# A change to a kernel

A Trainium2 kernel in raw Bass. Each change is traced through the code before it is run; then its result is given, and at the end why.

## The inputs

The reference program's inputs, by name, type and shape:

~~~text
x: float32 [16, 128, 256]
ctx_2048: float32 [16, 128, 256]
_lenS2: int32 [16]
mask_BxS2_bk0: bool [16, 128]
g_xattn: float32 [4]
g_ffn: float32 [4]
L0_ffn_w_gate_up: float32 [1408, 256]
L0_ffn_w_down: float32 [256, 704]
L1_xattn_decay: float32 []
L1_xattn_W_in: float32 [256, 256]
L1_xattn_b_in: float32 [256]
L1_xattn_W_out: float32 [256, 256]
L1_xattn_b_out: float32 [256]
L1_xattn_gamma: float32 [256]
L1_xattn_beta: float32 [256]
L1_ffn_factors: float32 [8, 256, 256]
L1_ffn_bias: float32 [256]
L2_ffn_gate_w: float32 [8, 256]
L2_ffn_w1: float32 [8, 128, 256]
L2_ffn_w2: float32 [8, 256, 128]
L2_ffn_w3: float32 [8, 128, 256]
L2_ffn_sw1: float32 [128, 256]
L2_ffn_sw2: float32 [256, 128]
L2_ffn_sw3: float32 [128, 256]
L3_xattn_w_q: float32 [256, 256]
L3_xattn_b_q: float32 [256]
L3_xattn_w_k: float32 [256, 256]
L3_xattn_b_k: float32 [256]
L3_xattn_w_v: float32 [256, 256]
L3_xattn_b_v: float32 [256]
L3_xattn_w_k_img: float32 [256, 256]
L3_xattn_b_k_img: float32 [256]
L3_xattn_w_v_img: float32 [256, 256]
L3_xattn_b_v_img: float32 [256]
L3_xattn_w_o: float32 [256, 256]
L3_xattn_b_o: float32 [256]
L3_xattn_g_q: float32 [256]
L3_xattn_g_k: float32 [256]
L3_xattn_g_k_img: float32 [256]
L3_ffn_Wr: float32 [256, 7]
L3_ffn_br: float32 [7]
L3_ffn_gate_bias: float32 [7]
L3_ffn_Wup: float32 [7, 256, 256]
L3_ffn_bup: float32 [7, 256]
L3_ffn_Wgate: float32 [7, 256, 256]
L3_ffn_bgate: float32 [7, 256]
L3_ffn_Wdown: float32 [7, 256, 256]
L3_ffn_bdown: float32 [7, 256]
L3_ffn_Wsu: float32 [256, 256]
L3_ffn_bsu: float32 [256]
L3_ffn_Wsg: float32 [256, 256]
L3_ffn_bsg: float32 [256]
L3_ffn_Wsd: float32 [256, 256]
L3_ffn_bsd: float32 [256]
~~~

## The kernel

This version passes the check below. Parts that the changes do not touch are left out, as marked.

~~~python
from contextlib import ExitStack
import numpy as np
import concourse.bass as bass
from concourse import mybir
F32 = mybir.dt.float32
BF16 = mybir.dt.bfloat16
U32 = mybir.dt.uint32
I32 = mybir.dt.int32
U8 = mybir.dt.uint8
ALU = mybir.AluOpType
ACT = mybir.ActivationFunctionType
AX = mybir.AxisListType
P = 128
NT = 16
D = 256
H = 16
HD = D // H
HV = 32
NC = 2
KR = 4
I0 = 704
HB = I0 // 2
E2 = 8
HID = 128
E3 = 7
N2 = (2 * NT * P - E2) // P + E2
N3 = (2 * NT * P - E3) // P + E3
# ... lines 28 to 34 stand in the diff
NG = NT // GT
GN = GT * P
MAGIC = 1.5 * 2.0 ** 23
NEG = -1.0e30
QMAX = 127.0
LN_EPS = 1e-5
RMS_EPS = 1e-6
N_BIAS = 5 * D
SHARED = {
    "m2.up": ("qf.gu", NT), "m3.up": ("qf.gu", 2 * NT + N2),
    "m2.silu": ("qf.silu", NT), "m3.silu": ("qf.silu", 2 * NT + N2),
    "m2.h": ("moe.h", 0), "m3.h": ("moe.h", NT + N2),
    "m2.turn": ("qf.htr", NT), "m3.turn": ("qf.htr", 2 * NT + N2),
    "m2.ht": ("qf.hout", NT), "m3.ht": ("qf.hout", 2 * NT + N2),
    "m2.down": ("qf.down", NT), "m3.down": ("qf.down", 2 * NT + N2),
    "m2.added": ("qf.y", NT), "m3.added": ("qf.y", 2 * NT), "m3.sum": ("mem.y", 0),
    "s2.tr": ("qf.xtr", NT), "s3.tr": ("qf.xtr", NT + N2),
    "s2.x": ("qf.xout", NT), "s3.x": ("qf.xout", NT + N2),
    "s2.y": ("qf.g", NT), "s3.y": ("qf.g", NT + N2),
    "s2.dest": ("qf.u", NT), "s3.dest": ("qf.u", NT + N2),
    "wp.mm": ("qf.hrs", NT), "wp.out": ("resid1", NT), "mixed": ("qf.hround", NT),
    "out3.bias": ("ln.sub", NT),
    "qkv.mm": ("kv.mm", NT), "qkv.out": ("kv.out", NT), "qkv.sq": ("kv.sq", NT), "qkv.sum": ("kv.tr", NT),
    "qkv.mean": ("kv.mean", NT), "qkv.rms": ("kv.rms", NT), "ln.nmr": ("kv.scaled", NT),
    "rt2.m": ("mask.add", 1), "rt3.m": ("mask.add", 2 + NG),
    "rt2.read": ("mask.valid", 1), "rt3.read": ("mask.valid", 2 + NG),
    "rt2.eid": ("mem.s3", 1), "rt3.eid": ("mem.s3", 3),
    "rt2.pos": ("tg", 1), "rt3.pos": ("tg", 1 + NG),
    "rt2.pre": ("dec.sel", 1), "rt3.pre": ("dec.sel", 2 + NG),
    "sent2.id": ("ones", 1), "sent3.id": ("ones", 1 + 2 * NG),
}
def loads(n, r, s):
    return 16 * len([i for i in range(n) if i % r == s])
def work3(i):
    if i < NS3:
        return i, None
    if i < NS3 + N3:
        return None, i - NS3
    return (i - N3 if i < NT + N3 else None), None
def wait(eng, sem, value):
    if isinstance(value, int) and value <= 0:
        return
    eng.wait_ge(sem, value)
def carry(eng, count):
    eng.sem_inc(count, 1)
def tile_pairs(eng, body, peel=1):
    for i in range(peel):
        body(2 * i, i == 0, False)
    with eng.Fori(peel, NT // 2 - 1) as i:
        body(2 * i, False, False)
    body(NT - 2, False, True)
def build(nc, a, out):
    with ExitStack() as ctx:
        def sb(name, shape, dt=F32):
            return ctx.enter_context(nc.sbuf_tensor(name, shape, dt))
        made = {}
        def sem(name):
            name = SHARED.get(name, (name, 0))[0]
            if name not in made:
                made[name] = ctx.enter_context(nc.semaphore(name))
            return made[name]
        def upto(eng, name, value):
            eng.wait_ge(sem(name), SHARED[name][1] + value)
        with ExitStack() as before:
            def sb1(name, shape):
                return before.enter_context(nc.sbuf_tensor(name, shape, F32))
            ctx_rows = sb1("ctx_rows", [P, NT, D])
            mid = sb1("mid", [P, 3840])
            ctx_cols = sb1("ctx_cols", [P, NT, 2, P])
            xt_all = sb1("xt_all", [P, 2, NT * P])
            w2d = sb1("w2d", [P, E2 + 1, D])
            late = sb1("late", [P, 4 * (E2 + 1) * HID])
            work = sb1("work", [P, 6176])
        sb("gap", [P, 4096 + 3840 + 4096 + 4096 + 2304 + 4608 + 6176])
        x = sb("x", [P, NT, D])
        xn = sb("xn", [P, 2, D])
        xt = sb("xt", [P, 2, 2, P])
        st6 = sb("st6", [P, 2, 6])
        mv = sb("mv", [P, NT, 2])
        var_eps = sb("var_eps", [P, 2])
# ... lines 115 to 246 left out
        blkf3 = part(wf, 320, N3)
        blk3 = part(wf, 360, N3, I32)
# ... lines 249 to 251 left out
        below3 = by_tile(part(wf, 768, N3 * E3), E3)
        eidf3 = part(wf, 1040, N3)
        eid3 = part(wf, 1080, N3, I32)
# ... lines 255 to 342 left out
        def _(sp):
# ... lines 344 to 467 left out
            for i in range(N3):
# ... lines 469 to 473 left out
            for r in range(4):
                sp.wait_ge(sem(f"back{r}"), loads(N2, 4, r) + loads(N3, 4, r))
            upto(sp, "m3.up", NS3 + N3)
            yr3 = y_rows3.rearrange("(k t p) d -> p k t d", k=2, p=P)
            for g in range(NG):
                for k in range(2):
                    if g == NG - 1 and k:
                        upto(sp, "m3.up", NT + N3)
                    sp.dma_start(yc[:, k, 4 * g:4 * g + 4, :], yr3[:, k, 4 * g:4 * g + 4, :]).then_inc(sem(f"load.x{g}"), 16)
            for g in range(NG):
                upto(sp, "mixed", 8 * (g + 1))
                sp.dma_start(outr[:, 4 * g:4 * g + 4, :], x[:, 4 * g:4 * g + 4, :]).then_inc(sem("stored"), 16)
            sp.wait_ge(sem("stored"), 16 * NG)
        @block.gpsimd
        def _(pool):
# ... lines 489 to 508 left out
            def send(L, xs, rows, pos):
# ... lines 510 to 529 left out
                for g in range(1, NG):
                    first(g)
                    second(g - 1)
                second(NG - 1)
# ... lines 534 to 704 left out
            send_back(3, N3, xd3, y3, y_rows3, dest3)
        @block.scalar
        def _(act):
# ... lines 708 to 870 left out
            score(NG - 1)
# ... lines 872 to 934 left out
            for i in range(NT + N3 + 2):
# ... lines 936 to 939 left out
                if s is not None:
                    upto(act, "s3.tr", s + 1)
                    if s >= 2:
                        upto(act, "m3.up", NS3 + s - 1)
                    act.activation(xt[:, s % 2], bank(6 + s % 2, D).rearrange("p (j n) -> p j n", j=2), ACT.Copy
                                   ).then_inc(sem("s3.x"), 1)
                if i < NT + N3:
                    upto(act, "m3.sum", i + 1)
                    act.activation(s3[:, i % 2, D:2 * D], s3[:, i % 2, D:2 * D], ACT.Silu).then_inc(sem("m3.silu"), 1)
                if 1 <= i <= NT + N3:
# ... lines 950 to 955 left out
        def _(dve):
# ... lines 957 to 1298 left out
            def choose(L, E, g, s, rt, cnt, m, oh, run, red):
# ... lines 1300 to 1308 left out
                if g < NG - 1:
# ... lines 1310 to 1321 left out
            def owners(L, E, n, ntile, below, eidf, eid, blkf, blk):
                def each(v):
                    return v.unsqueeze(1).to_broadcast([P, n, E])
                upto(dve, f"rt{L}.pre", NG + 1)
                dve.tensor_scalar(ntile[:, 0, 0:E], bank(7, E), 1.0 / P, 63.5 / P, ALU.mult, ALU.add).then_inc(sem(f"rt{L}.read"), 1)
                upto(dve, f"rt{L}.read", NG + 1)
# ... lines 1328 to 1354 left out
            for g in range(NG):
# ... lines 1356 to 1411 left out
            upto(dve, "m2.down", NT + N2)
            seq(dve.tensor_copy(run3[:, 0], e16[:, 0:E3]))
            dve.wait_ge(sem("load.w2"), 16 * 5)
            brb = br3[:, 0:1, :].to_broadcast([P, 4, E3])
            gbb = br3[:, 1:2, :].to_broadcast([P, 4, E3])
            def choose_last(g):
                q = slice(4 * g, 4 * g + 4)
                dve.wait_ge(sem("main7"), 4 * g + 4)
                dve.tensor_tensor(lg3[:, q, :], bank(LB3[g], 4 * E3).rearrange("p (t e) -> p t e", t=4), brb, ALU.add
                                  ).then_inc(sem("rt3.gate"), 1)
                dve.wait_ge(sem("rt3.gate"), g + 1)
                seq(dve.tensor_tensor(p3[:, q, :], lg3[:, q, :], gbb, ALU.add))
                choose(3, E3, g, p3[:, q, :], rt3, cnt3, m3, oh3, run3, red3)
            attention(3)
            def sums(i, e):
                upto(dve, "m3.up", i + 1)
                dve.tensor_tensor(s3[:, i % 2], bank(i % 2), b_up[:, e], ALU.add).then_inc(sem("m3.sum"), 1)
            def hidden(i):
                upto(dve, "m3.silu", i + 1)
                if i >= 2:
                    upto(dve, "m3.turn", i - 1)
                dve.tensor_tensor(h3[:, i % 2], s3[:, i % 2, 0:D], s3[:, i % 2, D:2 * D], ALU.mult).then_inc(sem("m3.h"), 1)
            def out_slot(s, e):
                upto(dve, "m3.down", NS3 + s + 1)
                if s >= 4:
                    dve.wait_ge(sem(f"back{s % 4}"), loads(N2, 4, s % 4) + 16 * (s // 4))
                dve.tensor_tensor(y3[:, s % 4], bank(4 + (NS3 + s) % 2, D), b_dn[:, e], ALU.add).then_inc(sem("s3.y"), 1)
            def add_shared(t, i):
                upto(dve, "m3.down", i + 1)
                dve.scalar_tensor_tensor(x[:, t, :], bank(4 + i % 2, D), tg[:, 7:8], x[:, t, :], ALU.mult, ALU.add
                                         ).then_inc(sem("m3.added"), 1)
            place(3, E3, 0, oh3, prod3, posf3, pos3)
            norm_rows(7, xs3, 12, NT)
            for g in range(1, NG):
                choose_last(g)
                place(3, E3, g, oh3, prod3, posf3, pos3)
            dve.wait_ge(sem("b3.shared"), 32)
            def shared_step(i):
                sums(i, E3)
                hidden(i)
            shared_step(0)
            shared_step(1)
            owners(3, E3, N3, ntile3, below3, eidf3, eid3, blkf3, blk3)
            shared_step(2)
            seq(dve.tensor_scalar(b_dn_gated, b_dn[:, E3], tg[:, 7:8], None, ALU.mult))
            seq(dve.tensor_tensor(p3[:, :, :], cnt3, offset[:, 1:2, 1:8].to_broadcast([P, NT, E3]), ALU.is_le))
            seq(dve.tensor_tensor(z3[:, :, :], lg3[:, :, :], p3[:, :, :], ALU.mult))
            seq(dve.tensor_scalar(p3[:, :, :], p3[:, :, :], -1.0, -NEG, ALU.add, ALU.mult))
            seq(dve.tensor_tensor(z3[:, :, :], z3[:, :, :], p3[:, :, :], ALU.add))
            seq(dve.tensor_reduce(mx3[:, 0], z3[:, :, :], AX.X, ALU.max))
            dve.tensor_tensor(z3[:, :, :], z3[:, :, :], mx3[:, 0].unsqueeze(2).to_broadcast([P, NT, E3]), ALU.subtract
                              ).then_inc(sem("rt3.sub"), 1)
            def returned(g):
                dve.wait_ge(sem(f"load.x{g}"), 16 + 32)
                for k in range(2):
                    for t in range(4 * g, 4 * g + 4):
                        upto(dve, "m3.added", t + 1)
                        if k:
                            upto(dve, "mixed", 8 * g + t - 4 * g + 1)
                        dve.scalar_tensor_tensor(x[:, t, :], yc[:, k, t, :], wk[k][:, t:t + 1], x[:, t, :], ALU.mult, ALU.add
                                                 ).then_inc(sem("mixed"), 1)
            expert = {}
            for i in range(NT + N3 + 2):
                s = work3(i + 1)[1]
                if s is not None:
                    if s == 0:
                        dve.wait_ge(sem("b3.load"), 32)
                        upto(dve, "rt3.eid", 1)
                    expert[i + 1] = dve.value_load(eid3[0:1, s:s + 1], min_val=0, max_val=E3 - 1)
                if 3 <= i < NT + N3:
                    sums(i, expert.get(i, E3))
                if i >= 2:
                    t, s = work3(i - 2)
                    if s is not None:
                        out_slot(s, expert[i - 2])
                    else:
                        if t % 4 == 0 or t == NS3:
                            xg = x[:, t:min(NT if t >= NS3 else NS3, t + 4 - t % 4), :]
                            n = xg.shape[1]
                            seq(dve.tensor_tensor(xg, xg, b_dn_gated.unsqueeze(1).to_broadcast([P, n, D]), ALU.add))
                        add_shared(t, i - 2)
                if 3 <= i < NT + N3:
                    hidden(i)
                if i == NT + N3 - 2:
                    returned(0)
                if i == 10:
                    dve.wait_ge(sem("rt3.exp"), 1)
                    seq(dve.tensor_reduce(mx3[:, 1], z3[:, :, :], AX.X, ALU.add))
                    seq(dve.reciprocal(mx3[:, 0], mx3[:, 1]))
                    seq(dve.tensor_scalar(mx3[:, 1], mx3[:, 0], tg[:, 7:8], None, ALU.mult))
                    seq(dve.tensor_tensor(p3[:, :, :], z3[:, :, :], mx3[:, 1].unsqueeze(2).to_broadcast([P, NT, E3]), ALU.mult))
                    for k in range(2):
                        seq(dve.tensor_tensor(wprod3[k], oh3[:, k], p3[:, :, :], ALU.mult))
                        seq(dve.tensor_reduce(wk[k], wprod3[k], AX.X, ALU.add))
            for g in range(1, NG):
                returned(g)
        @block.tensor
        def _(pe):
            mm = pe.matmul
            def front(L, t, u, guard):
                pe.wait_ge(sem("xn"), NT * L + t + 1)
                if isinstance(t, int) and t < 2:
                    guard(u)
                else:
                    pe.wait_ge(sem("front.out"), FRONT[L] + t - 1)
                for j in range(2):
                    op = pe.transpose(ps[:, TP + u, j * P:(j + 1) * P], xn[:, u, j * P:(j + 1) * P], ident[:, :])
                op.then_inc(sem("front.tr"), 1)
            pe.wait_ge(sem("load.const"), 16 * 11)
            for t in range(NT):
                pe.wait_ge(sem("xn"), t + 1)
                if t >= 8:
                    pe.wait_ge(sem("front.out"), t - 7)
                for j in range(2):
                    op = pe.transpose(ps[:, t % 8, j * P:(j + 1) * P], xn0[:, t, j * P:(j + 1) * P], ident[:, :])
                op.then_inc(sem("front.tr"), 1)
            def attention(A, last_sums=None):
                t0n = 0 if A == 0 else NT
                n0 = NC * t0n
                kz = kz0 if A == 0 else kz3
                def scores(t, c, u):
                    if c == 0:
                        pe.wait_ge(sem(f"att.k{t % KR}"), 8 * 16 * ((t0n + t) // KR + 1))
                    wait(pe, sem("att.subbed"), n0 + NC * t + c - 1)
                    if A == 0:
                        for b in range(2):
                            mm(bank(2 * c + b).rearrange("p (h k) -> p h k", h=4), ident_bf[:, :],
                               causal_bf[:, :].unsqueeze(1).to_broadcast([P, 4, P]), start=True, stop=False)
                    for b in range(2):
                        op = mm(bank(2 * c + b), cols(xt_all, t)[64 * b:64 * b + 64, c, :],
                                kz[64 * b:64 * b + 64, t % KR, c, :, :].rearrange("p h k -> p (h k)"),
                                start=(A != 0), stop=True, tile_position=(64 * b, 0))
                    op.then_inc(sem("att.scored"), 1)
                def turn(t, c, u):
                    pe.wait_ge(sem("att.exped"), n0 + NC * t + c + 1)
                    wait(pe, sem("att.evac"), n0 + NC * t + c)
                    for k in range(8):
                        op = pe.transpose(ps[:, 4 + k // 4, (k % 4) * P:(k % 4 + 1) * P], probs[:, u, c, k * P:(k + 1) * P],
                                          ident[:, :])
                    op.then_inc(sem("att.tr"), 1)
                def values(t, c, u):
                    pe.wait_ge(sem("att.evac"), n0 + NC * t + c + 1)
                    if c == 0:
                        pe.wait_ge(sem("att.staged"), t0n + t + 1)
                        wait(pe, sem("att.cols"), t0n + t)
                    for k in range(8):
                        b, g = k // 4, k % 4
                        op = mm(ps[32 * g:32 * g + HV, 6, (2 * c + b) * P:(2 * c + b + 1) * P], vaug[:, u, 8 * c + k, :],
                                probs_t[:, b, g * P:(g + 1) * P], start=True, stop=True, tile_position=(0, 32 * g))
                    op.then_inc(sem("att.pv"), 1)
                def turn_rows(t):
                    pe.wait_ge(sem("att.cols"), t0n + t + 1)
                    if A == 0:
                        wait(pe, sem("att.normed"), t)
                    else:
                        wait(pe, sem("resid6"), t)
                    for b in range(4):
                        op = pe.transpose(ps[:, 7, b * P:(b + 1) * P], o_cols[:, b * P:(b + 1) * P], ident[:, :])
                    op.then_inc(sem("att.rows"), 1)
                def turn_out(t, u):
                    pe.wait_ge(sem("att.normed"), NT + t + 1)
                    for j in range(2):
                        op = pe.transpose(ps[:, 7, j * P:(j + 1) * P], o_n[:, u, j * P:(j + 1) * P], ident[:, :])
                    op.then_inc(sem("out3.tr"), 1)
                def project_out(t):
                    pe.wait_ge(sem("out3.out"), t + 1)
                    for j in range(2):
                        op = mm(bank(7, 2 * D, D), o_t[:, j, :], w3o[:, j, :], start=(j == 0), stop=(j == 1))
                    op.then_inc(sem("out3.proj"), 1)
                scores(0, 0, 0)
                if A == 3:
                    last_sums()
                scores(0, 1, 0)
                for t in range(NT):
                    u = t % 2
                    if A == 3 and t == 0:
                        upto(pe, "qkv.mean", 1)
                    if t + 1 < NT:
# ... lines 1590 to 1781 left out
            def totals(L, E, run):
                upto(pe, f"rt{L}.m", NG + 1)
                mm(bank(7, E), ones_all, run[:, NG], start=True, stop=True).then_inc(sem(f"rt{L}.pre"), 1)
# ... lines 1785 to 1804 left out
            def fuse(e):
                pe.wait_ge(sem(f"load.st{e % 4}"), 16 * (e // 4 + 1))
                if e == 0:
                    upto(pe, "rt2.read", NG + 1)
# ... lines 1809 to 1864 left out
            for i in range(NT + N2 + 2):
# ... lines 1866 to 1879 left out
                if i == 1:
                    slots(2, E2, NG - 1, m2, run2)
# ... lines 1882 to 1886 left out
                if 1 <= i <= NT + N2:
                    if i == 1:
                        pe.wait_ge(sem("rt2.sig"), NG)
# ... lines 1890 to 1965 left out
            for i in range(NT + N3 + 2):
                t, s = work3(i)
                after = work3(i + 1)[1]
                if after is not None:
                    if after == 0:
                        upto(pe, "rt3.read", NG + 1)
# ... lines 1972 to 1980 left out
                if i == 1:
                    slots(3, E3, NG - 1, m3, run3)
# ... lines 1983 to 1987 left out
                if i == 1:
                    pe.wait_ge(sem("rt3.gate"), NG)
                if i >= 2:
                    down3(i - 2, expert[i - 2])
                if 1 <= i <= NT + N3:
# ... lines 1993 to 2071 left out
~~~

## The check

Each version is built for the chip and then run in the instruction-level simulator with its race detector on. The run must end, and the outputs must be finite and agree with the reference within bounds. A version can fail by a data race, a semaphore race, a deadlock, NaN or inf, wrong values, a read of memory that it has not written, or a refusal by the build. The simulator fills memory that was never written with NaN and refuses most reads of bytes that still belong to an earlier tile. The race detector takes semaphore waits and drains, with what follows from them, as order. Queue order serves between TensorE's matmuls and transposes, except in the row-tile case below; on another engine it does not order a compute instruction's write after an earlier compute instruction's read, whatever the distance. It also counts as data races, when nothing orders them, two engines on one PSUM bank and 32-partition quadrant, reads included; two matmuls from different row tiles of one tiling mode into one bank and quadrant; and two Pool instructions in which different Q7 cores both read or both write the same 16 partitions, the cores being counted from each operand's start partition. A wait on an engine's compute instruction covers its earlier compute instructions. Most reads of SBUF or PSUM bytes last written under another tensor's name are refused, padding included.

## Change 1, to the kernel above

~~~diff
--- before.py
+++ after.py
@@ -28,7 +28,7 @@
 NB2 = NT * E2 + 7
 NB3 = NT * E3 + 7
 RING = 6
-NS3 = 12
+NS3 = 16
 XW = D + 2
 PAD = 8192.0
 GT = 4
~~~

### Trace

1. The diff has one hunk: `NS3 = 12` becomes `NS3 = 16`. It touches `work3`, the SP wait on `m3.up` at `NS3 + N3`, ACT's `upto(act, "m3.up", NS3 + s - 1)`, `out_slot`'s `m3.down` target and bank `4 + (NS3 + s) % 2`, the bias test `t == NS3`, and any left-out line that uses NS3. No buffer or semaphore is added.

2. Constants: `N3 = (4096 - 7) // 128 + 7` = 31 + 7 = 38, so NT + N3 = 54. With NS3 at 12, items 0..11 are shared tiles, 12..49 are slots 0..37, and 50..53 are shared tiles 12..15. With NS3 at 16, items 0..15 are shared tiles and 16..53 are slots 0..37. The third branch `i - N3 if i < NT + N3` is never taken; i = 54 and 55 give (None, None).

3. Are the loop edges sound? At i = 15, `work3(16)[1]` is 0, so `expert[16]` is loaded after `rt3.eid`. `owners` ran before the loop. At i = 55, `work3(53)` is (None, 37) and `out_slot` runs with `expert[53]`, loaded at i = 52. No item is missed and no key is absent.

4. Is the bias added once per tile? Groups now start at t = 0, 4, 8, 12. At t = 12, `t >= NS3` is false, so the slice ends at min(16, 16) = 16 and n = 4. `t == NS3` would need t = 16, which never arises. Each tile gets the bias once, before its `add_shared`, with `seq` used on the write. This closes.

5. Do PSUM banks and down counts still match? Slot s is item 16 + s. `out_slot` waits for `m3.down` at 16 + s + 1 and reads bank 4 + (16 + s) % 2, while `add_shared` uses 4 + i % 2; the parity agrees. ACT, for slot s ≥ 2, waits for `m3.up` at 16 + s - 1, which is item 16 + s - 2, the previous user of `xt[:, s % 2]`. This closes. The PE bodies of the item loop are partly left out.

6. Does the return path still precede its consumer? The DVE line is `if i == NT + N3 - 2: returned(0)`, so at i = 52, a position that did not move. `returned(0)` starts with `dve.wait_ge(sem("load.x0"), 16 + 32)`. The 32 comes from the two SP loads of `yc` for g = 0, k = 0 and 1; the printed SP code issues them only after four waits, `sp.wait_ge(sem(f"back{r}"), loads(N2, 4, r) + loads(N3, 4, r))`, and then `m3.up` at NS3 + N3 = 54.

7. What do the `back` waits need? For r = 1, `loads(38, 4, 1)` counts slots 1, 5, ..., 37, ten slots, or 160, beyond the N2 part. `out_slot` for s ≥ 4 waits for `loads(N2, ...) + 16 * (s // 4)`, which shows one increment of 16 per returned slot on `back{s % 4}`. The full value therefore needs slot 37 sent from `y3[:, 1]`. The body of `send_back` is left out, but its data for slot 37 is written only by `out_slot(37, ...)`, which increments `s3.y`.

8. Where is that write on the DVE queue? `out_slot` for slot s runs at i = 16 + s + 2: slot 0 at 18, slot 17 at 35, slot 34 at 52, slot 35 at 53, slot 36 at 54, slot 37 at 55. At i = 52 the order is `sums(52)`, `out_slot(34)`, `hidden(52)`, then `returned(0)`. Slots 35, 36 and 37 lie behind that wait on the same engine.

9. Does the old value settle the count? With NS3 = 12, slot 37 was item 49 and its `out_slot` ran at i = 51, one trip before `returned(0)`; items 50 and 51 in the last two trips were shared tiles 12..15's tail. That slack of one trip is what the trip number 52 relied on; the change moves slot 37 four trips later.

10. Could another supply fill the count? `load.x0` has 16 from an earlier load and 32 from these two, as `16 + 32` says. `m3.up` at 54 is not the blocker: `sums(52)` is already issued, so item 53's up product may go ahead. The blocker is `back`: r = 3 wants slot 35, r = 0 slot 36 and r = 1 slot 37. The Trainium skill's architecture page gives each engine one instruction stream of its own, meeting the others only through semaphores, so nothing past the DVE wait can run early.

11. Weighing: the cycle is DVE `returned(0)` → SP `yc` loads → `back` counts → Pool's return of slots 35..37 → `s3.y` from DVE behind the wait. It holds on every schedule. No earlier race appears in the printed lines, since banks, parities and bias groups close. The forecast is that all engines stop near trip 52 of the last loop.

Verdict before the run: it deadlocks (chance of passing: 2 in 100).

### Result

The version deadlocked.

~~~text
DeadlockException: Deadlock detected!
simulate(): machine quiescent with 6 timeline(s) still parked — deadlock:
  Core 0: DVE waits for SP, SP waits for PL, PL waits for DVE.
  The program has branches, so an instruction said to be still to come may never run.
  Core 0: DVE is stuck at I-9420 (EventSemaphore, just before kernel.py:1471): load.x0 (Sem100) is 16 and must be >= 48. SP I-1731 (DMACopy, kernel.py:482) would add 16, but comes 2 instructions after I-1729, where SP is stuck; 1 more instruction would add to it.
  Core 0: SP is stuck at I-1729 (EventSemaphore, just before kernel.py:482): back0 (Sem161) is 304 and must be >= 320. PL I-3385 (DMACopy, kernel.py:551) would add 16, but comes 4 instructions after I-3379, where PL is stuck.
  Core 0: PL is stuck at I-3379 (RegisterMove, just before kernel.py:551): qf.g (Sem199) is 90 and must be >= 91. DVE I-9450 (TensorTensor, kernel.py:1438) would add 1, but comes 17 instructions after I-9420, where DVE is stuck; 2 more instructions would add to it.
  Core 0: PE is stuck at I-16750 (EventSemaphore, just before kernel.py:1963): qf.hout (Sem211) is 123 and must be >= 124. ACT I-5589 (Activation, kernel.py:953) would add 1, but comes 2 instructions after I-5586, where ACT is stuck; 1 more instruction would add to it.
  Core 0: ACT is stuck at I-5586 (Activation, kernel.py:948): mem.y (Sem227) is 53 and must be >= 54. DVE I-9441 (TensorTensor, kernel.py:1428) would add 1, but comes 14 instructions after I-9420, where DVE is stuck.
~~~

## Trying a fix

Steps 6 to 8 found it: DVE wants `load.x0` at 48 and has 16, SP wants `back0` at 320 and has 304, Pool wants `qf.g` at 91 and has 90. Slots 35 to 37 stand behind `returned(0)`, which must follow `out_slot` of slot 37, at trip NS3 + N3 + 1.

~~~diff
--- before.py
+++ after.py
@@ -1493,5 +1493,5 @@
                 if 3 <= i < NT + N3:
                     hidden(i)
-                if i == NT + N3 - 2:
+                if i == NS3 + N3 + 1:
                     returned(0)
                 if i == 10:
~~~

At i = 55, the last trip, `out_slot` for slot 37 comes before `returned(0)`. All 38 slots can then go back, `m3.up` reaches 54, and the `yc` loads raise `load.x0` to 48. The order of `mixed` stays the same. The remaining risk is a race of the `yc` loads with bytes whose layout is left out; the `back` waits now cover the last item, so this weighs little. Chance of passing: 88 in 100.

The patched version passed the check.

The run confirms that calling `returned(0)` on trip 55, after `out_slot` of slot 37, cures the fault. `NS3 = 16` is kept, and the patched version was not run on a chip. The call gives up any overlap of the first returned group with later trips, since 55 is the last. The forecast took the layout under `yc` as unknown, and the pass shows no race there.

## Why change 1 failed

The rule is that an engine has an instruction stream of its own and meets the others only through semaphores, as the Trainium skill's architecture page has it, and that nothing behind a blocked wait on DVE can run early. Before the change `out_slot` of the last slot ran on trip 51, ahead of `returned(0)` on trip 52, and the fixed trip number was safe only as long as that order held. The change moves that `out_slot` to trip 55, behind the wait that needs it. The skill's page on hangs lists unsatisfiable waits as a cause, so a chip would hang too (not run).

The trace in hindsight. The forecast was right. Step 8 decided it, with steps 6, 7 and 10 closing the cycle. Step 9 is false in "items 50 and 51 in the last two trips were shared tiles 12..15's tail": tiles 12..15 were the four items 50..53, finished on trips 52..55. Its one-trip slack and four-trip shift are right.

Step 10's "item 53's up product may go ahead" rested on left-out PE lines. The result leaves it plausible: ACT waits for the sum of item 53, and SP is stopped before its `m3.up` wait. Step 7 inferred the return's dependence on `s3.y` from a left-out body, and the message confirms it through Pool's wait on `qf.g`. The message also confirms the earlier 16 on `load.x0`. The patched version's pass bears out steps 3 to 5, which found the loop edges, bias groups, banks and counts sound.

To carry over. When a change reorders the items of a software pipeline, recompute the trip on which the last producer of each kind runs, and compare it with every wait pinned to a fixed trip on the same engine, following that wait through the other engines' queues.
